# A change to a kernel

A Trainium2 kernel in raw Bass. Each change is traced through the code before it is run; then its result is given, and at the end why.

## The inputs

The reference program's inputs, by name, type and shape:

~~~text
x: float32 [8, 256, 512]
ctx_2048: float32 [8, 256, 512]
L0_xattn_Wq: float32 [512, 512]
L0_xattn_Wk: float32 [128, 512]
L0_xattn_Wv: float32 [128, 512]
L0_xattn_Wfc: float32 [512, 512]
L0_xattn_bfc: float32 [512]
L0_ffn_gate_weight: float32 [8, 512]
L0_ffn_gate_w: float32 [8, 352, 512]
L0_ffn_up_w: float32 [8, 352, 512]
L0_ffn_down_w: float32 [8, 512, 352]
L0_ffn_sh_gate_w: float32 [704, 512]
L0_ffn_sh_up_w: float32 [704, 512]
L0_ffn_sh_down_w: float32 [512, 704]
~~~

## The kernel

This version passes the check below. Parts that the changes do not touch are left out, as marked.

~~~python
from contextlib import ExitStack
import concourse.bass as bass
from concourse import mybir
F32 = mybir.dt.float32
BF16 = mybir.dt.bfloat16
I32 = mybir.dt.int32
F16 = mybir.dt.float16
ALU = mybir.AluOpType
ACT = mybir.ActivationFunctionType
AX = mybir.AxisListType
P = 128
D = 512
KD = D // P
BATCH, SEQ = 8, 256
T = BATCH * SEQ
TILES = T // P
HEADS, GROUPS, HD = 32, 8, 16
HPG = HEADS // GROUPS
SCALE = HD ** -0.5
# ... lines 20 to 33 left out
BLOCKS, BT = 4, 512
TPB = BT // P
KQ = 1 + KD
PARTS_Q = (0, 0, 1)
PARTS_K = (0, 1, 0)
STACK = len(PARTS_Q) * HD
ROWS = STACK + 2
SIDES, SIDE = 2, P // 2
MG, HH, UB = 2, 2, BT // SEQ
UG = MG * UB
UNITS = BLOCKS * KD
NM = 2 * SIDES * MG * HH * UB
# ... lines 46 to 52 left out
FREE = 16
# ... lines 54 to 58 left out
def build(nc, x, ctxT, wqT, wkvT, wfcT, bfc, gwT, wgu, wdn, out):
    def dram(name, shape, dt=F32):
        return nc.dram_tensor(name, shape, dt, kind="Internal").ap()
    q_parts = dram("q_parts", (2, KD, BLOCKS, P, BT), F16)
    k_parts = dram("k_parts", (2, BLOCKS, P, BT), F16)
    o_parts = dram("o_parts", (BLOCKS, KD, P, BT))
    o_sums = dram("o_sums", (BLOCKS, KD, MG * HPG, BT))
    o_recs = dram("o_recs", (BLOCKS, KD, MG * HPG, BT))
# ... lines 67 to 77 left out
    with ExitStack() as ctx:
# ... lines 79 to 93 left out
        def dn_place(e, part):
            at = 2 * (DN0 + e * DN_W if e < NE else SHDN0 + (e - NE) * DN_W) + part * DN_W
# ... lines 96 to 100 left out
        q_words, k_words, v_words, p_words = MG * HH * BT // 2, MG * BT // 2, TPB * GROUPS * VW, 2 * HPG * SEQ
        P3_0 = SHGU0 - (KD * D + 4 * D + D)
        at = 0
        q_st = [words(at + s * q_words, q_words).bitcast(F16).rearrange("p (g h t) -> p g h t", g=MG, h=HH) for s in range(4)]
        at += 4 * q_words
        probs = [words(at + s * p_words, p_words).rearrange("p (k n) -> p k n", k=2) for s in range(2)]
        at += 2 * p_words
        v_res = [words(at + n * v_words, v_words).rearrange("p (a g c) -> p a g c", a=TPB, g=GROUPS) for n in range(BLOCKS)]
        at += BLOCKS * v_words
        P1_0 = at
        assert at <= GU0 + HELD * GU_W
        at = DN0 + (NE - HELD) * DN_W
        KV_0 = at
        k_st = [words(at + s * k_words, k_words).bitcast(F16).rearrange("p (g t) -> p g t", g=MG) for s in range(4)]
        at += 4 * k_words
        assert at <= P3_0
        x_in = [words(at + s * TPB * D, TPB * D).rearrange("p (a d) -> p a d", a=TPB) for s in range(3)]
        at += 3 * TPB * D
        xnT = [words(at + s * KD * BT, KD * BT).bitcast(F16).rearrange("p (s k t) -> p s k t", s=2, k=KD) for s in range(2)]
        at += 2 * KD * BT
        cxT = [words(at + s * KD * BT, KD * BT).rearrange("p (k t) -> p k t", k=KD) for s in range(2)]
        at += 2 * KD * BT
        assert at <= SHGU0 + SH * (GU_W + DN_W)
        at = P1_0
        wq_sb = words(at, KD * D).rearrange("p (k n) -> p k n", k=KD)
        at += KD * D
        wkv_sb = words(at, KD * 2 * P).rearrange("p (k n) -> p k n", k=KD)
        at += KD * 2 * P
        wq_words = words(at, KD * D)
        wq16 = wq_words.bitcast(F16).rearrange("p (s k n) -> p s k n", s=2, k=KD)
        at += KD * D
        parts = [words(at + s * BT, BT).bitcast(F16).rearrange("p (s t) -> p s t", s=2) for s in range(3)]
        at += 3 * BT
        max_stage = [words(at + s * HALF, HALF) for s in range(4)]
        at += 4 * HALF
        assert at <= KV_0
        assert P1_0 + HALF <= GU0 + HELD * GU_W
        stage_p2 = [words(P1_0, HALF), words(P3_0 + KD * D, HALF)]
        stage_p3 = [words(KV_0 + s * HALF, HALF) for s in range(2)] + [words(DN0 + DN_W, HALF)]
        assert KV_0 + 2 * HALF <= P3_0
        assert KV_0 + 4 * k_words + 2 * D <= P3_0
        V_LAST = P1_0 - v_words
        assert V_LAST >= GU0 + (HELD - 1) * GU_W and P1_0 + 2 * D <= GU0 + HELD * GU_W and v_words == 2 * D
# ... lines 144 to 150 stand in the diff
        oT = [words(at + s * D, D).rearrange("p (k t) -> p k t", k=KD) for s in range(TPB)]
        oT_rows = [words(at + s * D, D) for s in range(TPB)]
        at += TPB * D
        bfc_sb = words(at, D)
        at += D
        assert at == SHGU0
        rows = sb("rows", [P, 8 * D])
        def row(i):
            return rows[:, i * D:(i + 1) * D]
        ident = sb("ident", [P, P])
        tri = sb("tri", [P, P])
        ones = sb("ones", [P, P])
        lower = sb("lower", [P, NE // 2, NE // 2])
        iota_f = sb("iota_f", [P, SLOTS + 1])
        gw_sb = sb("gw_sb", [P, KD, NE])
        zero_row = sb("zero_row", [P, D])
        ln16_sb = sb("ln16_sb", [P, D])
        dn_tail = sb("dn_tail", [P, D])
        dn_max = sb("dn_max", [P, NE + SH])
        dn_max_all = sb("dn_max_all", [NE + SH, 1])
        dn_exp = sb("dn_exp", [P, NE + SH], I32)
        dn_scale_i = sb("dn_scale_i", [P, NE + SH], I32)
        dn_inv_i = sb("dn_inv_i", [P, NE + SH], I32)
        dn_scale, dn_inv = dn_scale_i[:].bitcast(F32), dn_inv_i[:].bitcast(F32)
        h_sum = sb("h_sum", [P, 2])
        h_scale_i = sb("h_scale_i", [P, 2], I32)
        h_scale = h_scale_i[:].bitcast(F32)
        h_root = sb("h_root", [P, 2])
        half_max = sb("half_max", [P, CUTS])
        w_max = sb("w_max", [P, NE + SH])
        w_max_all = sb("w_max_all", [NE + SH, 1])
        w_exp = sb("w_exp", [P, NE + SH], I32)
        w_scale_i = sb("w_scale_i", [P, NE + SH], I32)
        w_inv_i = sb("w_inv_i", [P, NE + SH], I32)
        w_scale, w_inv = w_scale_i[:].bitcast(F32), w_inv_i[:].bitcast(F32)
        inv_slot = sb("inv_slot", [P, SLOTS + 1, 2])
        inv_now = sb("inv_now", [P, 2, 2])
# ... lines 188 to 195 left out
        o_st = [rows[:, 2 * D * s:2 * D * (s + 1)].rearrange("p (g t) -> p g t", g=MG) for s in range(2)]
# ... lines 197 to 247 left out
        sum_sb = tile_cmp[:, P:2 * P]
# ... lines 249 to 286 left out
        st_ld = [sem(f"st_ld{s}") for s in range(4)]
        kones, v_ones = sem("kones"), sem("v_ones")
        max_ready, max_done, mxt_ready = sem("max_ready"), sem("max_done"), sem("mxt_ready")
        nm_first, nm_done, rec_done = sem("nm_first"), sem("nm_done"), sem("rec_done")
        nm_in = [sem(f"nm_in{s}") for s in range(4)]
        st_ready, exp_done, pv_ready, pv_evac = sem("st_ready"), sem("exp_done"), sem("pv_ready"), sem("pv_evac")
        sum_ld, rec_st, chunk_ld, chunk_st = sem("sum_ld"), sem("rec_st"), sem("chunk_ld"), sem("chunk_st")
        chunk_done, CHUNK_SEEN = wq_low, KD
        O_ST = 16 * (HPG + 1)
        attn_st = [sem(f"attn_st{s}") for s in range(2)]
# ... lines 297 to 345 left out
        def _(sp):
# ... lines 347 to 351 left out
                    for k in range(KD):
                        sp.dma_start(wkv_sb[:, k, :], wkvT[:, k, :]).then_inc(c_first[k], 16)
                        sp.dma_start(cxT[s][:, k, :], ctxT[n, :, k, :]).then_inc(c_first[k], 16)
                else:
                    sp.dma_start(cxT[s], ctxT[n]).then_inc(c_ld[s], 16)
            def load_x_block(n):
                if n >= 3:
                    sp.wait_ge(xT_ready, TPB * (n - 2))
                sp.dma_start(x_in[n % 3], x_blocks[n]).then_inc(x_ld[n % 3], 16)
            def load_half(h):
                if h >= 4:
                    sp.wait_ge(half_max_done, h - 3)
                sp.dma_start(max_stage[h % 4], wgu[h // 2, :, h % 2 * HALF:(h % 2 + 1) * HALF]).then_inc(max_ld[h % 4], 16)
            load_ctx(0)
            for s in range(2):
                sp.dma_start(wq_sb[:, 2 * s:2 * s + 2, :], wqT[:, 2 * s:2 * s + 2, :]).then_inc(wq_ld[s], 16)
            sp.wait_ge(c_first[KD - 1], 32)
            load_x_block(1)
            load_ctx(1)
            for h in range(2):
                load_half(h)
            load_x_block(2)
            for h in range(2, 4):
                load_half(h)
            def store_parts(n, l):
                sp.wait_ge(rest_done, KQ + KQ * n + l + 1)
                dst = k_parts[:, n] if l == 0 else q_parts[:, l - 1, n]
                par = (KQ * n + l) % 3
                sp.dma_start(dst.rearrange("s p t -> p s t"), parts[par]).then_inc(parts_st[par], 16)
            def load_ring(i):
                if i >= 3:
                    sp.wait_ge(dn_max_done, i - 2)
                sp.dma_start(dn_raw(i % 3), wdn[i]).then_inc(ring_ld[i % 3], 16)
            def load_down(e):
                if e < NE - 1:
                    sp.dma_start(dn_raw(e + 1), wdn[e]).then_inc(dn_ld_late if e in (5, 6) else dn_ld, 16)
                else:
# ... lines 389 to 405 stand in the diff
                    load_ctx(n + 2)
                if n == 1:
                    load_x_block(3)
                for l in range(KQ):
                    store_parts(n, l)
                    if KQ * n + l + 4 < CUTS:
                        load_half(KQ * n + l + 4)
                    if (n, l) in first_units:
                        if n == 1:
                            for b in range(3):
                                sp.wait_ge(parts_st[b], FREE + 16 * len(range(b, KQ, 3)))
                            sp.wait_ge(kones, 2 * 4)
                        load_unit(0, first_units[n, l])
            for b in range(3):
                sp.wait_ge(parts_st[b], FREE + 16 * len(range(b, BLOCKS * KQ, 3)))
            sp.wait_ge(kq_ready, KQ * BLOCKS)
            def nm_rows(v):
                sp.wait_ge(nm_done, v + 1)
                for part in range(2):
                    sp.dma_start(q_st[v % 4][STACK + part:STACK + part + SIDE + 1:SIDE].rearrange("a g h t -> a (g h t)"),
                                 nm[v % 2][:, part, :]).then_inc(nm_in[v % 4], 16)
            def store_attn(u):
                sp.wait_ge(pv_evac, MG * (u + 1))
                n, m, st = u // KD, u % KD, o_st[u % 2]
                sp.dma_start(o_sums[n, m].rearrange("(g c) t -> c g t", c=HPG),
                             st[HD:HD + VW * (HPG - 1) + 1:VW]).then_inc(attn_st[u % 2], 16)
                for c in range(HPG):
                    sp.dma_start(o_parts[n, m].rearrange("(g c d) t -> c d g t", g=MG, c=HPG)[c],
                                 st[VW * c:VW * c + HD]).then_inc(attn_st[u % 2], 16)
            nm_rows(1)
# ... lines 436 to 446 stand in the diff
                sp.wait_ge(chunk_st, 16 * KD * (t // TPB + 1))
                sp.dma_start(oT_rows[t % TPB], attnT_dram[t].rearrange("p k t -> p (k t)")).then_inc(a_ld[t % TPB], 16)
            def load_res_rows(b, s):
                sp.dma_start(res_in[s], xb_dram[bass.ds(b * 2 + s, 1)].rearrange("o p d -> (o p) d")).then_inc(r_ld[s], 16)
            for u in range(12, 16):
                if u + 2 < UNITS:
                    nm_rows(u + 2)
                for i in {12: (0, 1, 2), 13: (3, 4), 14: (6, 7, 8)}.get(u, ()):
                    load_ring(i)
                if u == 15:
                    sp.wait_ge(attn_st[0], FREE + O_ST * UNITS // 2)
                    for s in range(2):
                        sp.wait_ge(xb_st[s], 16 * TILES // 2)
                    for s in range(2):
# ... lines 461 to 473 stand in the diff
                sp.wait_ge(ln16_done, t + 1)
                sp.dma_start(tile_of(xnT_dram, t), ln16[s]).then_inc(lnt_stored[s], 16)
            def store_x2(t, s):
                sp.wait_ge(x2_done, t + 1)
                sp.dma_start(tile_of(x2_dram, t), x2_sb[s]).then_inc(x2_stored[s], 16)
            def store_xn2(t, s):
                sp.wait_ge(ln2_done, t + 1)
                sp.dma_start(tile_of(xn2_dram, t), xn2_sb[s]).then_inc(xn2_stored[s], 16)
            for t in range(TILES - 2):
                if t + TPB < TILES:
                    load_attn(t + TPB)
# ... lines 485 to 490 stand in the diff
                store_lnT(t - 2, t % 2)
                store_x2(t, t % 2)
                sp.wait_ge(fc_ready, t - 1)
                sp.wait_ge(lnt_stored[t % 2], FREE + 16)
                sp.dma_start(first_xT[t % 2], xnT_dram[t % 2]).then_inc(sx_ld[t % 2], 16)
                store_xn2(t, t % 2)
            def h_rows(w):
                s = w % 2
                sp.wait_ge(h_cut, w + 1)
                if w >= 2:
                    sp.wait_ge(dn_done, w - 1)
                sp.dma_start(hT[s][:].rearrange("p a j t -> p (a j) t"), h_sb[s][:].bitcast(F16),
                             transpose=True).then_inc(hT_ld[s], 16)
            store_lnT(TILES - 2, 0)
            h_rows(0)
            store_lnT(TILES - 1, 1)
            for s in range(2):
                sp.wait_ge(lnt_stored[s], FREE + 16 * TILES // 2)
                sp.wait_ge(x2_stored[s], FREE + 16 * TILES // 2)
                sp.wait_ge(xn2_stored[s], FREE + 16 * TILES // 2)
            def load_shared(t, s):
                sp.dma_start(xT[s], tile_of(xnT_dram, t)).then_inc(sx_ld[s], 16)
            def load_res_x2(t, s):
                sp.dma_start(tok_in[s], tile_of(x2_dram, t)).then_inc(x2_ld[s], 16)
            def store_base(t, s):
                sp.wait_ge(y_evac, 2 * t + 2)
                sp.dma_start(tile_of(x2_dram, t), tok_in[s]).then_inc(base_st[s], 16)
            for t in range(2):
                load_shared(t + 2, t)
            for w in range(B0):
                t, c = w // 2, w % 2
                if c == 1 and 2 <= t < EARLY - 2:
                    sp.wait_ge(u_ready, w + 1)
                    load_shared(t + 2, t % 2)
                if w >= 4 and c == 0:
                    store_base(t - 2, t % 2)
# ... lines 527 to 576 left out
            def store_pair(m, side):
                store_out(m + side * EARLY, late_done(m) if side else early_done(m), 2 * m + side)
            def load_pair(m, side):
                if m < EARLY:
                    load_res(m + side * EARLY, 2 * m + side)
            for w in range(C0, TOTAL):
# ... lines 583 to 601 left out
                if m == 0:
                    store_slots(w - B0 - 2, w % 2)
                    if c == 1:
                        for first in range(2):
                            for side in range(2):
                                load_pair(first, side)
# ... lines 608 to 614 left out
        def _(pool):
# ... lines 616 to 633 left out
            for n in range(BLOCKS):
                nc.gpsimd.memset(v_res[n], 0.0).then_inc(v_ones, 1)
                pool.wait_ge(v_ones, 2 * n + 1)
                nc.gpsimd.memset(v_res[n][:, :, :, HD:HD + 1], 1.0).then_inc(v_ones, 1)
            pool.wait_ge(v_ones, 2 * BLOCKS)
            pool.wait_ge(ln_done, 2 * TPB)
            for s in range(4):
                for side in range(SIDES):
                    nc.gpsimd.memset(k_st[s][SIDE * side + SIDE // 2:SIDE * (side + 1)], ONE).then_inc(kones, 1)
            pool.wait_ge(kones, 4 * SIDES)
# ... lines 644 to 653 left out
                nc.gpsimd.dma_start(stage_p3[h % 3], wgu[h // 2, :, h % 2 * HALF:(h % 2 + 1) * HALF]).then_inc(gu_ld[h % 3], 16)
            def scaled_weights(c):
                return stage_p2[c % 2] if c < CUTS_P2 else stage_p3[(c - CUTS_P2) % 3], w_scale[:, cut_order[c] // 2:cut_order[c] // 2 + 1]
            def scale_weights(c):
                stage, scale = scaled_weights(c)
                pool.wait_ge(gu_first, c + 1)
                nc.gpsimd.tensor_tensor(stage, stage, scale.broadcast_to([P, HALF]), ALU.mult).then_inc(gu_scaled, 1)
            def pool_cuts(c):
                return c + 1 if c < CUTS_P2 else CUTS_P2 + (c - CUTS_P2) // 2 + 1
            def second_part(c):
                stage, _ = scaled_weights(c)
                high, low = cut_place(cut_order[c])
                pool.wait_ge(gu_scaled, pool_cuts(c))
                nc.gpsimd.tensor_tensor(low, stage, high, ALU.subtract).then_inc(gu_cut, 1)
                pool.wait_ge(gu_cut, pool_cuts(c))
            def cut_weights(c):
                stage, scale = scaled_weights(c)
                high, _ = cut_place(cut_order[c])
                pool.wait_ge(gu_ld[c % 2], 16 * (c // 2 + 1))
                nc.gpsimd.tensor_tensor(high, stage, scale.broadcast_to([P, HALF]), ALU.mult).then_inc(gu_first, 1)
                scale_weights(c)
                second_part(c)
                if c + 2 < CUTS_P2:
                    load_cut(c + 2)
            pool.wait_ge(kq_ready, KQ * BLOCKS)
            pool.wait_ge(scale_done, 1)
            for b in range(3):
                pool.wait_ge(parts_st[b], FREE + 16 * len(range(b, BLOCKS * KQ, 3)))
            for c in range(2):
                load_cut(c)
            def load_x(t):
                if t >= 2:
                    pool.wait_ge(xb_st[t % 2], t // 2 * 16)
                nc.gpsimd.dma_start(xb_sb[t % 2], x_tiles[t]).then_inc(xb_ld[t % 2], 16)
            def add_bias(t):
                pool.wait_ge(xb_ld[t % 2], t // 2 * 16 + 16)
# ... lines 690 to 707 stand in the diff
            def scale_chunk(i, loaded):
                n, m, s = i // KD, i % KD, chunk_set(i)
                pool.wait_ge(chunk_ld, 32 * loaded)
                nc.gpsimd.tensor_tensor(chunk_raw[s], chunk_raw[s], chunk_rec[s], ALU.mult).then_inc(chunk_done, 1)
                pool.wait_ge(chunk_done, CHUNK_SEEN + i + 1)
                nc.gpsimd.dma_start(attnT_dram[n * TPB:(n + 1) * TPB, :, m, :].rearrange("a p t -> p a t"),
                                    chunk_raw[s].rearrange("p (a t) -> p a t", a=TPB)).then_inc(chunk_st, 16)
            pool.wait_ge(w_fc, 48)
            load_x(0)
# ... lines 717 to 738 stand in the diff
                for j, raw in enumerate(pieces):
                    scaled = nc.gpsimd.tensor_tensor(raw, raw, dn_scale[:, e:e + 1].broadcast_to([P, n]), ALU.mult)
                scaled.then_inc(dn_scaled, 1)
                pool.wait_ge(dn_scaled, count)
                for j, raw in enumerate(pieces):
                    part = nc.gpsimd.tensor_tensor(dn_place(e, 1)[:, j * n:(j + 1) * n], raw,
# ... lines 745 to 755 stand in the diff
                if h == 0:
                    for i in range(last, last + 2):
                        load_chunk(i)
                if h % 2 == 0:
                    scale_weights(c)
                    second_part(c)
                else:
                    pool.wait_ge(gu_cut_v, h // 2 + 1)
                if h == 1:
                    for i in range(last, last + 2):
                        scale_chunk(i, last + 2)
                    for i in range(last + 2, last + 4):
                        load_chunk(i)
                if h == 3:
                    for i in range(last + 2, last + 4):
                        scale_chunk(i, last + 4)
                if h + 3 < 2 * HELD:
                    load_held(h + 3)
            for c in range(SH):
                dn_second(NE + c, c + 1, [dn_raw((NE + c) % 3)])
            pool.wait_ge(pre_ready, 1)
            nc.gpsimd.iota(lane_iota, [[1, P]], base=0, channel_multiplier=0,
                           allow_small_or_imprecise_dtypes=True).then_inc(iotas, 1)
            nc.gpsimd.iota(tok_id, [[P, TILES]], base=0, channel_multiplier=1,
                           allow_small_or_imprecise_dtypes=True).then_inc(iotas, 1)
            def gather_slot(m):
                if m >= 2:
                    pool.wait_ge(xt_ready, m - 1)
                nc.gpsimd.indirect_dma_start(
                    out=slot_in[m % 2], out_offset=None, in_=xn2_rows,
                    in_offset=bass.IndirectOffsetOnAxis(ap=slot_tok[:, m:m + 1], axis=0)).then_inc(slot_ld[m % 2], 16)
            pool.wait_ge(toks_done, 1)
            for s in range(2):
                pool.wait_ge(xn2_stored[s], FREE + 16 * TILES // 2)
            for m in range(SLOTS):
                gather_slot(m)
            for s in range(2):
                pool.wait_ge(y_st[s], FREE + 16 * ((SLOTS + 1 - s) // 2))
            for q in range(2 * EARLY):
# ... lines 795 to 799 left out
                for to, idx in ((gather_1[q], p1_i), (gather_2[q], p2_i)):
                    nc.gpsimd.indirect_dma_start(
                        out=to, out_offset=None, in_=slot_y,
                        in_offset=bass.IndirectOffsetOnAxis(ap=idx[:, t:t + 1], axis=0)).then_inc(gat_ld[q % 4], 16)
        @block.scalar
        def _(act):
            act.dma_start(x_in[0], x_blocks[0]).then_inc(x_ld[0], 16)
            for stored in parts_st + lnt_stored:
                act.sem_inc(stored, FREE)
            act.wait_ge(consts, 2)
            def cut_first(n, l):
# ... lines 811 to 814 left out
                act.wait_ge(parts_st[par], FREE + 16 * uses)
# ... lines 816 to 824 left out
            def neg_max_rows(v, s, par):
                act.wait_ge(nm_done, v + 1)
                for part in range(2):
                    act.dma_start(q_st[s][STACK + part:STACK + part + SIDE + 1:SIDE].rearrange("a g h t -> a (g h t)"),
                                  nm[par][:, part, :]).then_inc(nm_in[s], 16)
# ... lines 830 to 838 left out
            def v_out(n):
                act.wait_ge(v_ready, n + 1)
                act.wait_ge(v_ones, 2 * n + 2)
                nc.scalar.copy(v_res[n][:, :, :, 0:HD],
# ... lines 843 to 882 left out
            def attn_out(p):
                u, g = p // MG, p % MG
                act.wait_ge(pv_ready, UB * (p + 1))
                act.wait_ge(attn_st[u % 2], FREE + O_ST * (u // 2))
                nc.scalar.copy(o_st[u % 2][:, g, :], bank[6]).then_inc(pv_evac, 1)
            for G in range(UNITS * UG):
                n = G // (UG * KD)
# ... lines 890 to 898 left out
            attn_out(UNITS * MG - 1)
            def lnt_out(t, s, stored):
                act.wait_ge(lnt_ready, t + 1)
                act.wait_ge(lnt_stored[s], stored * 16 + FREE)
                nc.scalar.activation(ln16[s][:, 0:D], bank[4 + s][:], ACT.Copy, scale=X_SCALE)
                nc.scalar.copy(lnT[s], bank[4 + s][:]).then_inc(lnt_evac, 1)
            def gate_out(t, s):
                act.wait_ge(gate_ready, t + 1)
                nc.scalar.copy(logits[:, bass.ds(t, 1), :], bank[6 + s][:, 0:NE].unsqueeze(1)).then_inc(gate_evac, 1)
# ... lines 908 to 914 left out
            def dn_first(e, pieces):
                for j, raw in enumerate(pieces):
                    n = DN_W // len(pieces)
                    part = nc.scalar.activation(dn_place(e, 0)[:, j * n:(j + 1) * n], raw, ACT.Copy, scale=dn_scale[:, e:e + 1])
                part.then_inc(dn_high, 1)
            def first_part(h):
                if h >= 2 * (HELD - 1):
                    act.wait_ge(chunk_st, 16 * UNITS)
# ... lines 923 to 1011 left out
        def _(pe):
# ... lines 1013 to 1025 left out
                if a == TPB - 1:
                    mm.then_inc(v_ready, 1)
            def project_q(n, m, between=None):
                if n > 0:
                    pe.wait_ge(rest_done, n * KQ + Q_BANKS[n][m] + 1)
                else:
                    pe.wait_ge(wq_low, m + 1)
                if n == BLOCKS - 1 and m == KD - 1:
                    pe.wait_ge(rest_done, (n + 1) * KQ + 2)
                if n == BLOCKS - 1 and Q_BANKS[n][m] == 3:
                    pe.wait_ge(nm_done, 1)
                if Q_BANKS[n][m] == 4:
                    pe.wait_ge(kq_read, n + 2)
                for k in range(KD):
                    for i, (xp, wp) in enumerate(((0, 0), (0, 1), (1, 0))):
                        mm = nc.tensor.matmul(bank[Q_BANKS[n][m]], wq16[:, wp, k, m * P:(m + 1) * P], xnT[n % 2][:, xp, k, :],
                                              start=(k == 0 and i == 0), stop=(k == KD - 1 and i == 2))
                    if k == KD - 1:
                        mm.then_inc(kq_ready, 1)
                    if between is not None and k % 2 == 1:
                        between(k // 2)
            def top_transpose(c, at):
                nc.tensor.transpose(at[0:1, 0:P], kq_max[:, c:c + 1], ident[:]).then_inc(kq_t, 1)
            def top_back(i, at):
                pe.wait_ge(kq_row_done, i + 1)
                nc.tensor.transpose(at[:, P:P + 1], kq_row[i % 2], ident[0:1, 0:1]).then_inc(kq_tt, 1)
            def max_fill(v, s, j, qt, banks=(0, 2)):
                two = banks[0] != banks[1]
                if not (isinstance(v, int) and v == 0 and j == 0 and qt == 0):
                    pe.wait_ge(max_done, v * (2 * UG) + (2 * j + qt - (1 if two else 0)))
                g, b = j // UB, j % UB
                for side in reversed(range(SIDES)):
                    for h in range(HH):
                        lo, hi = SIDE * side, SIDE * side + STACK
                        mm = nc.tensor.matmul(bank[banks[qt] + side][:, h * SEQ:(h + 1) * SEQ],
                                              q_st[s][lo:hi, g, h, b * SEQ + qt * P:b * SEQ + (qt + 1) * P],
                                              k_st[s][lo:hi, g, b * SEQ:(b + 1) * SEQ], start=True, stop=True,
# ... lines 1063 to 1069 stand in the diff
            def x_transpose(n, a):
                if n < 2:
                    pe.wait_ge(ln_done, n * TPB + a + 1)
                else:
                    pe.wait_ge(ln_pool, (n - 2) * TPB + a + 1)
                if n > 0 and a >= 2:
                    pe.wait_ge(rest_done, n * KQ + a)
                for k in range(KD):
                    tr = nc.tensor.transpose(bank[XT_BANKS[a]][:, k * P:(k + 1) * P],
                                             x_in[n % 3][:, a, k * P:(k + 1) * P], ident[:])
                tr.then_inc(xT_ready, 1)
            for n in range(BLOCKS):
                last = n == BLOCKS - 1
                project_k(n)
                if n == 0:
                    for a in range(TPB):
                        x_transpose(0, a)
                    project_v(0, 0)
                    project_v(0, 1)
                    pe.wait_ge(consts, 2)
                    pe.wait_ge(wq_square, 1)
                    top_transpose(WQ, bank[3])
                    project_v(0, 2)
                    top_back(0, bank[3])
                    pe.wait_ge(kq_max_done, 1)
                    top_transpose(0, bank[4])
                    project_v(0, 3)
                else:
                    if last:
                        pe.wait_ge(rest_done, n * KQ + 4)
                        max_transpose(0, 0, to=3)
                    for a in range(TPB):
                        x_transpose(n, a)
                    pe.wait_ge(v_free, n + 1)
                    project_v(n, 0)
                    project_v(n, 1)
                    pe.wait_ge(rest_done, n * KQ + KQ)
# ... lines 1107 to 1119 left out
            def score_fill(G, f):
                u, j = G // UG, G % UG
                s, g, b, kt, side = u % 4, j // UB, j % UB, f // 2, f % 2
                if G * FILLS + f >= 2:
                    pe.wait_ge(exp_done, G * FILLS + f - 1)
                lo, hi = SIDE * side, SIDE * side + ROWS
                nc.tensor.matmul(bank[4 + side].rearrange("p (h t) -> p h t", h=HH),
                                 k_st[s][lo:hi, g, b * SEQ + kt * P:b * SEQ + (kt + 1) * P],
                                 q_st[s][lo:hi, g, :, b * SEQ:(b + 1) * SEQ], start=True, stop=True,
                                 tile_position=(lo, 0)).then_inc(st_ready, 1)
            def pv_part(G, kt):
                u, j = G // UG, G % UG
# ... lines 1132 to 1135 left out
                v_now = v_res[u // KD][:, b * UB + kt, MG * (u % KD) + g, :]
# ... lines 1137 to 1150 left out
            for G in range(UNITS * UG):
                u, j = G // UG, G % UG
# ... lines 1153 to 1161 left out
                if G + 1 < UNITS * UG:
                    if j == UG - 1:
# ... lines 1164 to 1169 left out
                if G + 1 < UNITS * UG:
                    score_fill(G + 1, 1)
                if j == 0 and has_next:
                    pe.wait_ge(nm_done, u + 1)
                    if G == UG:
# ... lines 1175 to 1185 left out
            LAST = UNITS * UG - 1
            pv_part(LAST, 1)
            pe.wait_ge(max_done, UNITS * 2 * UG)
# ... lines 1189 to 1257 left out
            def shared_gu(c):
                def columns(part, k, which):
                    at = 2 * (SHGU0 + c * GU_W) + part * GU_W + (2 * k + which) * F
                    return weights16[:, at:at + F]
                return columns
            def shared_dn(c):
                return lambda part, j: dn_place(NE + c, part)[:, j * D:(j + 1) * D]
            def routed_gu(m):
                off = pe.value_load(gu_off[0:1, bass.ds(m, 1)], min_val=0, max_val=(NE - 1) * 2 * GU_W)
                return lambda part, k, which: weights16[:, bass.ds(off + (2 * GU0 + part * GU_W + (2 * k + which) * F), F)]
            def routed_dn(m):
                off = pe.value_load(dn_off[0:1, bass.ds(m, 1)], min_val=0, max_val=(NE - 1) * 2 * DN_W)
                return lambda part, j: weights16[:, bass.ds(off + (2 * DN0 + part * DN_W + j * D), D)]
# ... lines 1271 to 1302 left out
            def early_tile(t, s, n, first=None, second=None):
                early_up(t, s, n, 0)
                if first is not None:
                    first()
# ... lines 1307 to 1311 left out
            early_tile(2, 0, 1, first=count_tokens)
            early_tile(3, 1, 1)
            early_tile(4, 0, 2)
            early_tile(5, 1, 2, first=fill_table)
# ... lines 1316 to 1331 left out
            early_tile(EARLY - 1, 1, EARLY // 2 - 1, first=lambda: slot_transpose(0, 0, 0),
# ... lines 1333 to 1390 left out
        def _(dve):
# ... lines 1392 to 1414 left out
            for stored in attn_st + x2_stored + xn2_stored + y_st:
                dve.sem_inc(stored, FREE)
# ... lines 1417 to 1437 left out
            def reduce(v, par, j, qt, banks=(0, 2)):
                dve.wait_ge(max_ready, v * (2 * UG) + (2 * j + qt + 1))
                to = mx[par].rearrange("p (a g h b q) -> p a g h b q", a=SIDES, g=MG, h=HH, b=UB)
                nc.vector.tensor_reduce(to[:, :, j // UB, :, j % UB, qt],
                                        psum[:, banks[qt] * 512:(banks[qt] + 2) * 512]
                                        .rearrange("p (a h k) -> p a h k", a=SIDES, h=HH),
# ... lines 1444 to 1448 left out
            def top_of_all(i, at):
# ... lines 1450 to 1452 left out
                nc.vector.tensor_copy(kq_row[i % 2], kq_all[i % 2].broadcast_to([1, P])).then_inc(kq_row_done, 1)
# ... lines 1454 to 1528 left out
                    norm_block(1 + n)
                for l in range(1, KQ):
                    if v >= 0:
                        reduce(v, v, l - 1, 0, (6, 6))
                        if l > 1:
                            cut_rest(n, l - 1)
                        reduce(v, v, l - 1, 1, (6, 6))
                    else:
                        cut_rest(n, l)
                    if n == 1 and l == 2:
                        norm_block(3)
                if v >= 0:
                    cut_rest(n, KQ - 1)
            links = first_link.count[0]
            def sum_recs(n):
                dve.wait_ge(sum_ld, 16 * (n + 1))
                nc.vector.reciprocal(sum_sb, sum_sb).then_inc(rec_done, 1)
            def dn_abs_max(i):
                dve.wait_ge(ring_ld[i % 3], 16 * (i // 3 + 1))
                nc.vector.tensor_reduce(dn_max[:, i:i + 1], dn_raw(i % 3), AX.X, ALU.max,
                                        apply_absolute_value=True).then_inc(dn_max_done, 1)
            assert CUTS == KQ * BLOCKS
            link = chain(links)
            def expert_scales():
                dve.wait_ge(w_max_tt, 1)
                link(nc.vector.tensor_scalar(w_max[:], bank[7][:, P:P + NE + SH], 2.0 ** -100, None, ALU.max))
                link(nc.vector.tensor_scalar(w_exp[:], w_max[:].bitcast(I32), 0.5, float(127 << 22), ALU.mult, ALU.add))
                link(nc.vector.tensor_scalar(w_exp[:], w_exp[:], 0x7F800000, None, ALU.bitwise_and))
                nc.vector.tensor_scalar(w_scale_i[:], w_exp[:], -1.0, float((2 * 127 + TOP_EXP) << 23), ALU.mult, ALU.add)
                nc.vector.tensor_scalar(w_inv_i[:], w_exp[:], float((TOP_EXP + 10) << 23), None,
                                        ALU.subtract).then_inc(scale_done, 1)
            for G in range(UNITS * UG):
                u, j = G // UG, G % UG
                has_max, has_next = u + 2 < UNITS, u + 1 < UNITS
                if not has_max:
                    dn_abs_max((u - UNITS + 2) * UG + j)
                if has_max:
# ... lines 1566 to 1572 stand in the diff
                    nc.vector.tensor_reduce(w_max[:], half_max[:].rearrange("p (e h) -> p e h", h=2), AX.X,
                                            ALU.max).then_inc(w_max_done, 1)
                    dve.wait_ge(w_max_t, 1)
                    nc.vector.tensor_reduce(w_max_all[:], bank[7][0:NE + SH, 0:P], AX.X, ALU.max).then_inc(w_max_b0, 1)
                    dve.wait_ge(w_max_b0, 1)
                    nc.vector.tensor_copy(w_max_first, w_max_all[:].broadcast_to([NE + SH, P])).then_inc(w_max_b, 1)
                if has_max:
                    reduce(u + 2, u % 2, j, 1)
                if G == 2:
                    expert_scales()
            links += link.count[0]
            dn_abs_max(2 * UG)
            dn_abs_max(2 * UG + 1)
            def cut_rows(t, s):
                dve.wait_ge(lnt_evac, t + 1)
                nc.vector.scalar_tensor_tensor(ln16[s][:, D:2 * D], bank[4 + s], X_SCALE, ln16[s][:, 0:D],
                                               ALU.mult, ALU.subtract).then_inc(ln16_done, 1)
            def residual_norm(t, s, n):
                link = chain(t * LN2_STEPS + links)
                dve.wait_ge(fc_ready, t + 1)
                dve.wait_ge(r_ld[s], n * 16 + 16)
                dve.wait_ge(x2_stored[s], n * 16 + FREE)
                if t == 0:
                    dve.wait_ge(attn_st[1], FREE + O_ST * UNITS // 2)
                    dve.wait_ge(pv_evac, UNITS * MG)
                nc.vector.tensor_tensor(x2_sb[s], bank[2 + s][:], res_in[s], ALU.add).then_inc(x2_done, 1)
                dve.wait_ge(x2_done, t + 1)
                link(nc.vector.bn_stats(stats[:, 0, :], x2_sb[s]))
                link(nc.vector.bn_aggr(mv[:, 0, :], stats[:, 0, :]))
                nc.vector.tensor_scalar(var_e[:, 0:1], mv[:, 0, 1:2], EPS, None, ALU.add).then_inc(var_done, 1)
                if not (isinstance(t, int) and t < 2):
                    cut_rows(t - 2, s)
                dve.wait_ge(std_done, t + (BLOCKS + 1))
                newton(link, 1, rstd[:, 0:1])
                dve.wait_ge(xn2_stored[s], n * 16 + FREE)
                nc.vector.tensor_scalar(xn2_sb[s], x2_sb[s], mv[:, 0, 0:1], rstd[:, 0:1],
                                        ALU.subtract, ALU.mult).then_inc(ln2_done, 1)
# ... lines 1610 to 1621 left out
            nc.vector.tensor_copy(w_max_rows, dn_max_all[:].broadcast_to([NE + SH, P])).then_inc(w_max_b, 1)
# ... lines 1623 to 1639 left out
            def bc(ap, axis, n):
                shape = list(ap.shape)
                return ap.unsqueeze(axis).broadcast_to(shape[:axis] + [n] + shape[axis:])
# ... lines 1643 to 1681 left out
            def compare_groups():
                for s in range(2):
                    dve.wait_ge(xn2_stored[s], FREE + 16 * TILES // 2)
                    dve.wait_ge(lnt_stored[s], FREE + 16 * TILES // 2)
# ... lines 1686 to 1795 left out
            def dn_second(e, pieces):
                dve.wait_ge(dn_high, SH + e + 1)
                n = DN_W // len(pieces)
                for j, raw in enumerate(pieces):
                    part = nc.vector.scalar_tensor_tensor(dn_place(e, 1)[:, j * n:(j + 1) * n], raw, dn_scale[:, e:e + 1],
                                                          dn_place(e, 0)[:, j * n:(j + 1) * n], ALU.mult, ALU.subtract)
                part.then_inc(dn_cut, 1)
# ... lines 1803 to 1885 left out
            def slot_evac(m, s):
# ... lines 1887 to 1892 left out
                nc.vector.tensor_copy(inv_now[:, s:s + 1, :], inv_slot[:, bass.ds(m, 1), :]).then_inc(xt_evac, 1)
            def slot_result(m, s, n):
                dve.wait_ge(dn_done, m + (B0 + 1))
                dve.wait_ge(y_factor, m + (B0 + 1))
                dve.wait_ge(y_st[s], n * 16 + FREE)
# ... lines 1898 to 1916 left out
            def slot_inv(m, s):
                dve.wait_ge(y_factor, m + (B0 - 1))
                nc.vector.tensor_copy(inv_now[:, s:s + 1, :], inv_slot[:, bass.ds(m, 1), :]).then_inc(xt_evac, 1)
# ... lines 1920 to 2036 left out
def _inputs(x, ctx, Wq, Wk, Wv, Wfc, bfc, gate, gate_w, up_w, down_w, sh_gate, sh_up, sh_down):
# ... lines 2038 to 2040 left out
    def dims_first(w):
        return np.ascontiguousarray(w.reshape(GROUPS, HD, D).transpose(1, 0, 2).reshape(-1, D))
    def sides_first(w):
        return np.ascontiguousarray(w.reshape(KD, MG, SIDES, HH, HD, D).transpose(0, 4, 2, 1, 3, 5).reshape(-1, D))
    ctxT = np.ascontiguousarray(ctx.reshape(T, D).T.reshape(KD, P, BLOCKS, BT).transpose(2, 1, 0, 3))
# ... lines 2046 to 2074 left out
~~~

## The check

Each version is built for the chip and then run in the instruction-level simulator with its race detector on. The run must end, and the outputs must be finite and agree with the reference within bounds. A version can fail by a data race, a semaphore race, a deadlock, NaN or inf, wrong values, a read of memory that it has not written, or a refusal by the build. The simulator fills memory that was never written with NaN and refuses most reads of bytes that still belong to an earlier tile.

## Change 1, to the kernel above

~~~diff
--- before.py
+++ after.py
@@ -144,7 +144,7 @@
         chunk_at = [KV_0 + 4 * k_words, P1_0, V_LAST]
         chunk_raw, chunk_rec = [words(at, D) for at in chunk_at], [words(at + D, D) for at in chunk_at]
         def chunk_set(i):
-            return 0 if i < 6 else 1 if i < 3 * KD else 1 + i % 2
+            return i % 2 if i < 3 * KD else 1 + i % 2
         at = P3_0
         wfc_sb = words(at, KD * D).rearrange("p (k n) -> p k n", k=KD)
         at += KD * D
@@ -389,17 +389,16 @@
                     for j, to in enumerate((zero_row, ln16_sb, dn_tail)):
                         sp.dma_start(to[:], wdn[e, :, j * D:(j + 1) * D]).then_inc(dn_ld_last, 16)
             def load_unit(n, m):
+                q_of = [q_parts[part, m, n].rearrange("(d a x) t -> a d (x t)", d=HD, a=SIDES) for part in range(2)]
+                k_of = k_parts[:, n].rearrange("s (d a x) t -> a d s (x t)", d=HD, a=KD)[m]
                 for side in range(SIDES):
-                    for i in range(len(PARTS_Q)):
-                        at = SIDE * side + HD * i
-                        sp.dma_start(
-                            q_st[m][at:at + HD].rearrange("d g h t -> d (g h t)"),
-                            q_parts[PARTS_Q[i], m, bass.ds(n, 1)]
-                            .rearrange("o (d a x) t -> (o a) d (x t)", d=HD, a=SIDES)[side]).then_inc(st_ld[m], 16)
-                        sp.dma_start(
-                            k_st[m][at:at + HD].rearrange("d g t -> d (g t)"),
-                            k_parts[PARTS_K[i], bass.ds(n, 1)]
-                            .rearrange("o (d a x) t -> (o a) d (x t)", d=HD, a=KD)[m]).then_inc(st_ld[m], 16)
+                    at = SIDE * side
+                    sp.dma_start(q_st[m][at:at + 2 * HD].rearrange("d g h t -> d (g h t)"),
+                                 q_of[0][side].unsqueeze(1).broadcast_to([HD, 2, HH * MG * BT])).then_inc(st_ld[m], 16)
+                    sp.dma_start(k_st[m][at:at + 2 * HD].rearrange("d g t -> d (g t)"), k_of).then_inc(st_ld[m], 16)
+                    at += 2 * HD
+                    sp.dma_start(q_st[m][at:at + HD].rearrange("d g h t -> d (g h t)"), q_of[1][side]).then_inc(st_ld[m], 16)
+                    sp.dma_start(k_st[m][at:at + HD].rearrange("d g t -> d (g t)"), k_of[:, 0, :]).then_inc(st_ld[m], 16)
             first_units = {(1, 2): 0, (2, 1): 1, (2, 3): 2, (3, 2): 3}
             for n in range(BLOCKS):
                 if n + 2 < BLOCKS:
@@ -436,11 +435,22 @@
             sp.dma_start(wfc_sb, wfcT).then_inc(w_fc, 16)
             sp.dma_start(bfc_sb, bfc.partition_broadcast(P)).then_inc(w_fc, 16)
             sp.dma_start(gw_sb[:], gwT).then_inc(w_fc, 16)
+            def load_sums(n):
+                for s in range(2):
+                    sp.wait_ge(attn_st[s], FREE + O_ST * KD // 2 * (n + 1))
+                sp.dma_start(sum_sb, o_sums[n].rearrange("m h (q t) -> (m h q) t", t=P)).then_inc(sum_ld, 16)
+            def store_recs(n):
+                sp.wait_ge(rec_done, n + 1)
+                sp.dma_start(o_recs[n].rearrange("m h (q t) -> (m h q) t", t=P), sum_sb).then_inc(rec_st, 16)
             for u in range(1, UNITS - 3):
                 nm_rows(u + 1)
                 sp.wait_ge(pv_ready, u * UG)
                 load_unit((u + 3) // KD, (u + 3) % KD)
                 store_attn(u - 1)
+                if u in (5, 9):
+                    load_sums(u // KD - 1)
+                if u in (6, 10):
+                    store_recs(u // KD - 1)
             def load_attn(t):
                 if t >= TPB:
                     sp.wait_ge(fc_ready, t - TPB + 1)
@@ -461,13 +471,16 @@
                         load_res_rows(0, s)
                 store_attn(u)
                 if u == 13:
+                    load_sums(u // KD - 1)
+                    load_ring(5)
+                    store_recs(u // KD - 1)
+                if u == 14:
+                    load_ring(9)
+                if u == 15:
                     sp.wait_ge(gu_cut, CUTS_P2)
                     for t in range(TPB):
                         load_attn(t)
-                if u == 13:
-                    load_ring(5)
-                if u == 14:
-                    load_ring(9)
+            load_sums(BLOCKS - 1)
             def tile_of(dram_tiles, t):
                 return dram_tiles[bass.ds(t, 1)].rearrange("o p d -> (o p) d")
             def store_lnT(t, s):
@@ -485,6 +498,8 @@
                 if t >= 2:
                     store_lnT(t - 2, t % 2)
                 store_x2(t, t % 2)
+                if t == 3:
+                    store_recs(BLOCKS - 1)
                 load_res_rows(t // 2 + 1, t % 2)
                 store_xn2(t, t % 2)
             for t in range(TILES - 2, TILES):
@@ -690,18 +705,11 @@
                 nc.gpsimd.tensor_tensor(xb_sb[t % 2], xb_sb[t % 2], bfc_sb, ALU.add).then_inc(xb_done, 1)
                 pool.wait_ge(xb_done, t + 1)
                 nc.gpsimd.dma_start(xb_dram[t], xb_sb[t % 2]).then_inc(xb_st[t % 2], 16)
-            def load_sums(n):
-                for s in range(2):
-                    pool.wait_ge(attn_st[s], FREE + O_ST * KD // 2 * (n + 1))
-                nc.gpsimd.dma_start(sum_sb, o_sums[n].rearrange("m h (q t) -> (m h q) t", t=P)).then_inc(sum_ld, 16)
-            def store_recs(n):
-                pool.wait_ge(rec_done, n + 1)
-                nc.gpsimd.dma_start(o_recs[n].rearrange("m h (q t) -> (m h q) t", t=P), sum_sb).then_inc(rec_st, 16)
             def load_chunk(i):
                 n, m, s = i // KD, i % KD, chunk_set(i)
                 pool.wait_ge(rec_st, 16 * (n + 1))
-                if i > 0:
-                    pool.wait_ge(chunk_st, 16 * (i - i % 2 if i >= (BLOCKS - 1) * KD else i))
+                if i > 1:
+                    pool.wait_ge(chunk_st, 16 * (i - i % 2))
                 nc.gpsimd.dma_start(chunk_raw[s], o_parts[n, m]).then_inc(chunk_ld, 16)
                 nc.gpsimd.dma_start(chunk_rec[s],
                                     o_recs[n, m].unsqueeze(1).broadcast_to([MG * HPG, HD, BT])).then_inc(chunk_ld, 16)
@@ -717,22 +725,16 @@
             for t in range(TILES):
                 if t < CUTS_P2:
                     pool.wait_ge(nm_done, t + 3)
-                i = t - TPB - 1
-                if i >= 0:
-                    load_chunk(i)
-                if t % TPB == 0 and t > 0:
-                    load_sums(t // TPB - 1)
                 if t < CUTS_P2:
                     cut_weights(t)
                 if t + 1 < TILES:
                     load_x(t + 1)
                 add_bias(t)
-                if i >= 0:
-                    scale_chunk(i, i + 1)
-                if t % TPB == 0 and t > 0:
-                    store_recs(t // TPB - 1)
-            load_chunk(3 * KD - 1)
-            scale_chunk(3 * KD - 1, 3 * KD)
+            for first in range(0, 3 * KD, 2):
+                for i in range(first, first + 2):
+                    load_chunk(i)
+                for i in range(first, first + 2):
+                    scale_chunk(i, first + 2)
             def dn_second(e, count, pieces):
                 pool.wait_ge(dn_high, count)
                 n = DN_W // len(pieces)
@@ -745,11 +747,9 @@
                                                    dn_place(e, 0)[:, j * n:(j + 1) * n], ALU.subtract)
                 part.then_inc(dn_cut, 1)
             pool.wait_ge(pv_evac, UNITS * MG)
-            load_sums(BLOCKS - 1)
             pool.wait_ge(dn_max_done, NE + SH)
             for h in range(3):
                 load_held(h)
-            store_recs(BLOCKS - 1)
             last = (BLOCKS - 1) * KD
             for c in range(CUTS_P2, CUTS):
                 h = c - CUTS_P2
@@ -1063,7 +1063,7 @@
                                               tile_position=(lo, 0))
                 mm.then_inc(max_ready, 1)
             def unit_ready(v, s, n):
-                pe.wait_ge(st_ld[s], (n + 1) * (16 * 2 * SIDES * len(PARTS_Q)))
+                pe.wait_ge(st_ld[s], (n + 1) * (16 * 2 * SIDES * 2))
             def max_transpose(v, par, to):
                 pe.wait_ge(max_done, v * (2 * UG) + 2 * UG)
                 nc.tensor.transpose(bank[to][0:NM, MXT:MXT + P], mx[par], ident[:]).then_inc(mxt_ready, 1)
@@ -1566,7 +1566,7 @@
                     reduce(u + 2, u % 2, j, 0)
                 if j == 0 and has_next:
                     neg_max_part(u + 1, (u + 1) % 2)
-                if j == UG - 1 and u % KD == 1 and u > 1:
+                if j == 1 and u % KD == 2 and u > KD:
                     sum_recs(u // KD - 1)
                 if G == 1:
                     dve.wait_ge(half_max_done, CUTS)
~~~

### Trace

1. The hunks in order.
 - `chunk_set`: sets 0/1 alternate for i<12, then 1/2.
 - `load_unit`: q_st/k_st rows are filled by four DMAs per side, with part rows interleaved (st_ld).
 - SP gains `load_sums` and `store_recs` (sum_sb, sum_ld, rec_done, rec_st), at u=5,9 and 6,10.
 - SP u=13 now does sums, ring 5 and recs; u=14 does ring 9; u=15 does the gu_cut wait and load_attn. `load_sums(3)` follows.
 - SP t=3 does `store_recs(3)`.
 - Pool loses both helpers, and the `load_chunk` wait changes.
 - Pool's chunks 0..11 now all stand behind the tile loop, in pairs; 0..10 move there, and 11 already stood there.
 - Pool loses `load_sums(3)` and `store_recs(3)` around load_held.
 - The PE st_ld threshold changes.
 - DVE `sum_recs` moves to j=1 of u=6,10,14.

2. Shapes in load_unit. `q_parts[part, m, n]` is [128,512]. With d=16, a=2, x=4, `q_of[0][side]` is [16,2048]. Broadcast gives [16,2,2048], which is 32 rows of 2048, and the destination is q_st[at:at+32] viewed as [32,2048]. `k_of` is [16,2,1024] and its destination is [32,1024]. The element counts agree. A source of more dims than its destination already stands in `chunk_rec[s]` fed from a [8,16,512] source. The destination takes its partitions from dim 0, and only the DRAM source repeats, which the DMA rules allow.

3. Does the interleave keep the product? Row 2d+s holds q0[d] against k_s[d], and rows 32..47 hold q1[d] against k0[d]. The sum is q0k0 + q0k1 + q1k0, as PARTS_Q/PARTS_K gave. Rows 48 and 49 are untouched, so the ones and negative maxima stay. The values are the same up to summation order.

4. st_ld: four DMAs × 2 sides × 16 = 128, and the wait is 16*2*2*2 = 128 per use. The counts match.

5. Can load_sums see a mixed attn_st count? At SP u=5, `store_attn(4)` is already issued, and the wait is FREE + 80*2*1 on each parity. Unit 4's store follows pv_evac, which follows ACT's wait `attn_st[u % 2]` ≥ FREE + 80*2. Units 0 and 2 are therefore complete before unit 4 adds anything. Units 1 and 3 are the only ones on parity 1. The same holds at u=9 (80*4) and u=13 (80*6).

6. Deadlock around u=13. SP issues load_sums(2), then load_ring(5), which waits dn_max_done 3, so it waits for dn_abs_max(2) at DVE u=14, j=2. Before that DVE runs sum_recs(2) at j=1, needing sum_ld 48, whose load is already issued. Rings 0..4 were issued, ring 3 needing dn_max_done 1 and ring 4 needing 2. Is ring 4 stuck? It is issued at SP u=13 before load_sums(2) and needs dn_abs_max(1), which is DVE u=14, j=1. In the printed code `dn_abs_max` comes first in an iteration and sum_recs later in it, so dn_max_done reaches 2. No cycle. nm_rows(15) was issued at SP u=13 before the rings, so PE goes on. At u=15, load_attn waits chunk_st 64; chunks 0..3 need only rec_st 16 and Pool's tile loop.

7. sum_sb reuse. It is one buffer, `tile_cmp[:, P:2*P]`. The sequence for n=0 is: SP load (u=5), DVE reciprocal (u=6), SP store reading sum_sb (u=6, rec_st to 16). For n=1, SP u=9 issues the load that writes sum_sb. What orders this write after the store's read? `load_sums` waits only on attn_st[0] and attn_st[1]. Between u=6 and u=9 SP waits nm_done, pv_ready, pv_evac, and none of these comes from a waiter on rec_st.

8. The only printed waiter of rec_st is Pool's load_chunk: `pool.wait_ge(rec_st, 16 * (n + 1))`. In the earlier code Pool ran load_chunk(3) at t=8 just before load_sums(1), so that wait covered the reuse. Now Pool first waits on rec_st after all 16 tiles, and SP does not look at Pool inside u=1..12. The removed block took the ordering with it.

9. Does the shared SP queue order them? The Trainium skill's DMA page says that nothing orders DMAs across the 16 engines, and that the ordering an author has is the completion semaphore. It does say that within one queue of one engine, an earlier descriptor has finished reading once a later one completes. That is no order across the engines. In time, three units lie between store and load, so the values would probably survive; as an order, the read of store_recs(0) and the write of load_sums(1) have none.

10. The same pair recurs: store_recs(1) at u=10 against load_sums(2) at u=13, and store_recs(2) at u=13 against load_sums(3) after u=15. At u=15 load_attn waits chunk_st 64, which implies rec_st 16 only, so 48 is not covered.

11. Chunk buffers against held staging. Down weights split into three pieces of D (zero_row, ln16_sb, dn_tail), so DN_W=1536; by the input shapes F=352, so HALF=4*352=1408 words. stage_p3[1] spans KV_0+1408..2816. k_words is 512, so chunk set 0 spans KV_0+2048..3072. They overlap. Chunk 10 now uses set 0, and its store is issued in the last pair. Pool then waits pv_evac and dn_max_done and calls load_held(1), which writes stage_p3[1]. Before, chunk 5 was the last on set 0 and chunk 6 waited chunk_st 96. Now the first printed wait beyond chunk_st 160 is load_chunk(12). The first lines of load_held are left out, so this one stays likely, not proven.

12. Chunk pairs themselves: load_chunk(2) waits 16*2 and load_chunk(3) waits 16*(3-1)=32. Both sets are then free. chunk_ld is waited at 32*(first+2), the full total issued. Set 1 at P1_0 overlaps stage_p2[0], but every second_part in the tile loop ends with a gu_cut wait, so that closes.

13. store_recs(3) at t=3 needs sum_recs(3) on DVE, whose call is in left-out lines. It cannot be judged here.

14. Weighing. The load_unit rewrite and its counts hold, and no cycle shows. The first fault met is the unordered write of sum_sb by load_sums(1) after store_recs(0), present on every schedule as a missing order; chunk 10's store against load_held(1) is a second candidate. The forecast is a data race report on sum_sb. The remaining doubt is whether the detector treats two DMAs on the SP queue as ordered for a write after a read.

Verdict before the run: it fails with a data race (chance of passing: 22 in 100).

### Result

The version passed the check. It also gave the right result on a Trainium2 chip.

## Why change 1 passed

A near version deadlocked:

~~~text
DeadlockException: Deadlock detected!
simulate(): machine quiescent with 51 timeline(s) still parked — deadlock:
  core 0 I-1467: parked on SemWait { wait: SyncWait { sync_type: semaphore, id: 179, ant_name: Some("rec_st"), wait_mode: sem_ge_imm, wait_value: Some(48), wait_reg: None }, receive_overhead_ns: 8 }
  core 0 I-2705: parked on SemWait { wait: SyncWait { sync_type: semaphore, id: 132, ant_name: Some("var_done"), wait_mode: sem_ge_imm, wait_value: Some(5), wait_reg: None }, receive_overhead_ns: 8 }
[cut]
~~~

From that version to this one:

~~~diff
--- before.py
+++ after.py
@@ -472,9 +472,10 @@
                 store_attn(u)
                 if u == 13:
+                    load_sums(u // KD - 1)
                     load_ring(5)
-                    load_sums(u // KD - 1)
+                    store_recs(u // KD - 1)
                 if u == 14:
                     load_ring(9)
-                    store_recs(u // KD - 1)
+                if u == 15:
                     sp.wait_ge(gu_cut, CUTS_P2)
                     for t in range(TPB):
~~~

The easiest place to break is SP's order at `u == 13`. `load_ring(5)` waits for `dn_max_done` 3, which comes from `dn_abs_max(2)` at DVE's u=14, j=2. One trip earlier, at j=1, DVE now runs `sum_recs(2)`, which waits for `sum_ld` 48, the third `load_sums`. Here `load_sums(u // KD - 1)` stands ahead of `load_ring(5)`, so DVE gets past j=1.

The near version puts the ring first: SP waits for DVE and DVE waits for SP. `store_recs(2)` is never reached. The message's `rec_st` 48 fits Pool at `load_chunk(8)`, and `var_done` 5 fits the first `residual_norm`, behind the stuck DVE. The SP and DVE waits are cut from the message, but the printed code shows the cycle.

The reuse of `sum_sb` also holds. After each of `store_recs(0)` to `store_recs(2)`, SP issues later `store_attn` calls, and the next `load_sums` waits for the full `attn_st` of the first two of them, one on each parity. The Trainium skill's DMA page says a semaphore increment is a strongly ordered write, landing after every earlier write from that SDMA engine. The 16-row `o_parts` stores likely use all 16 engines, so the earlier store is finished.

The trace in hindsight. Step 7 went wrong. It says `load_sums` "waits only on attn_st[0] and attn_st[1]" and assumes that this says nothing of the earlier store. `load_sums(1)` waits FREE + 80*4 on each parity, which includes `store_attn(6)` and `store_attn(7)`, issued at u=7 and u=8, after `store_recs(0)` at u=6. Step 9 cited the page's rule on reads but not its strongly ordered increment, which works per engine, so its conclusion that the read and the write have no order is false. The race forecast of step 14 rests on the same error.

Step 10 fails the same way: units 10 and 11 follow `store_recs(1)`, and units 14 and 15 follow `store_recs(2)`. Step 8 is right that Pool's `rec_st` wait now comes only after the tile loop, but wrong that the order was lost with it.

Step 5 carries its reason over to u=13 too simply: `store_attn(12)` and `store_attn(13)` are both issued before `load_sums(2)`, so the parity 1 count is protected there by ACT's wait `attn_st[u % 2]` as well; its conclusion holds. Step 6 closed the real deadlock risk correctly. Step 11's overlap of chunk set 0 with `stage_p3[1]` is in the passing version; the run reports no race there, and the printed lines show no wait that orders it.

To carry over. When DMA waits move onto another engine's queue, check each blocking wait against what the signalling engine must first receive from later entries of that queue. Before calling a buffer's reuse unordered, check whether a full semaphore wait covers DMAs issued after the earlier one on the same queue and the same SDMA engines.
